# A change to a kernel

A Trainium2 kernel in raw Bass. Each change is traced through the code before it is run; then its result is given, and at the end why.

## The inputs

From the reference program:

~~~python
kernel_name = 'mk_vit_tower_d1_tok_img768_r4_f3a22c'
~~~

The reference program's inputs, by name, type and shape:

~~~text
x: float32 [8, 3, 96, 96]
L0_tok_w: float32 [192, 3, 8, 8]
L0_tok_b: float32 [192]
L0_attn_W_in: float32 [192, 902]
L0_attn_conv_w: float32 [512, 4]
L0_attn_conv_b: float32 [512]
L0_attn_dt_bias: float32 [6]
L0_attn_A_log: float32 [6]
L0_attn_D: float32 [6]
L0_attn_norm_w: float32 [384]
L0_attn_W_out: float32 [384, 192]
L0_ffn_ln1_w: float32 [192]
L0_ffn_ln1_b: float32 [192]
L0_ffn_ln2_w: float32 [192]
L0_ffn_ln2_b: float32 [192]
L0_ffn_attn_qkv_w: float32 [192, 576]
L0_ffn_attn_qkv_b: float32 [576]
L0_ffn_attn_proj_w: float32 [192, 192]
L0_ffn_attn_proj_b: float32 [192]
L0_ffn_w_g: float32 [192, 8]
L0_ffn_exp_fc_w: float32 [8, 192, 768]
L0_ffn_exp_fc_b: float32 [8, 1, 768]
L0_ffn_exp_proj_w: float32 [8, 768, 192]
L0_ffn_exp_proj_b: float32 [8, 1, 192]
~~~

## The kernel

This version passes the check below. Parts that the changes do not touch are left out, as marked.

~~~python
from contextlib import ExitStack
import concourse.bass as bass
from concourse import mybir
ALU = mybir.AluOpType
ACT = mybir.ActivationFunctionType
F32 = mybir.dt.float32
BF16 = mybir.dt.bfloat16
I32 = mybir.dt.int32
AX = mybir.AxisListType
IMAGES = 8
CHANNELS, SIDE, PATCH = 3, 96, 8
GRID = SIDE // PATCH
TOKENS = GRID * GRID
T = TOKENS // 2
TILES = 2 * IMAGES
D = 192
HALF = D // 2
NTOK = IMAGES * TOKENS
D_INNER = 2 * D
HEADS, HEAD = 6, 64
STATE = 64
NCH = (D_INNER + 2 * STATE) // 128
TAPS = 4
D_PROJ = 2 * D_INNER + 2 * STATE + HEADS
AHEADS, AHEAD = 12, 16
PAD = 32
GROUPS = AHEADS // 4
EXPERTS = 8
CAP = 360
CHUNK = CAP // 3
FF = 4 * D
FT = FF // 128
ROW = D + EXPERTS + 1
GATE0, TOKCOL = D, D + EXPERTS
SLOTS = EXPERTS * CAP
OUT_OF_RANGE = 8192.0
EPS = 1e-5
QMAX = 127.0
MAGIC = 12582912.0
assert CAP == int(2 * 1.25 * NTOK // EXPERTS) and CAP % 2 == 0 and NTOK == TILES * T
def tower(nc, a, out):
    with ExitStack() as ctx:
        def sb(name, shape, dt=F32):
            return ctx.enter_context(nc.sbuf_tensor(name, shape, dt))
        def over(arena, at, shape, dt=F32):
            names = "abcdef"[:len(shape) - 1]
            size = 1
            for n in shape[1:]:
                size *= n
            end = at + (size if dt == F32 else size // 2)
            view = arena[0:shape[0], at:end]
            if dt != F32:
                view = view.bitcast(dt)
            return view.rearrange(f"p ({' '.join(names)}) -> p {' '.join(names)}", **dict(zip(names, shape[1:]))), end
        def sem(name):
            return ctx.enter_context(nc.semaphore(name))
        xslots = nc.dram_tensor("xslots", [SLOTS, ROW], F32, kind="Internal").ap()
        ysum = nc.dram_tensor("ysum", [NTOK + CAP, D], F32, kind="Internal").ap()
        ps = ctx.enter_context(nc.psum_tensor("ps", [128, 8, 512], F32))
# ... lines 60 to 62 left out
        probs, n = over(arena_p, 0, [T, GROUPS, 4, 3, T])
        probsT, _ = over(arena_p, n, [T, GROUPS, 4, 3, T])
# ... lines 65 to 77 left out
        xd, _ = over(arena_q, 0, [T, TILES, ROW])
        ident = sb("ident", [128, 128])
        identb = sb("identb", [128, 128], BF16)
        r_le_t = sb("r_le_t", [T, T], BF16)
        r_gt_s = sb("r_gt_s", [T, T], BF16)
        r_lt_t = sb("r_lt_t", [T, T], BF16)
        onesb = sb("onesb", [T, T], BF16)
        onecol = sb("onecol", [128, 1])
        sumrow = sb("sumrow", [128, 128])
        causal = sb("causal", [T, 3, T])
        maskneg = sb("maskneg", [T, 3, T], BF16)
        minus_half = sb("minus_half", [T, TILES])
        revw = sb("revw", [T, TILES, EXPERTS])
        restart = sb("restart", [T, EXPERTS * 2 * TILES])
        win = sb("win", [HALF, 2, D_PROJ])
# ... lines 93 to 106 left out
        vb = sb("vb", [T, D])
# ... lines 108 to 152 left out
        cbm = sb("cbm", [T, 3, T])
        yg = sb("yg", [128, 3, TOKENS])
        ysq = sb("ysq", [128, 3, TOKENS])
        msq = sb("msq", [T, 2])
        rms = sb("rms", [T, 2])
        xh = sb("xh", [T, 2, 2, D])
        xT = sb("xT", [HALF, 2, TOKENS])
        qs = sb("qs", [128, GROUPS, TOKENS])
        ks = sb("ks", [128, GROUPS, TOKENS])
        vaug = sb("vaug", [T, 2, AHEADS, PAD])
        smax = sb("smax", [T, 3, 4, 2])
        rden = sb("rden", [128, GROUPS, TOKENS])
        pvs = yg
        att = ysq
        x1 = sb("x1", [T, 2, D])
        xh2 = sb("xh2", [T, 2, D])
        x2 = sb("x2", [T, 2, D])
        x2T = sb("x2T", [HALF, 2, TOKENS])
        base = sb("base", [T, 2, D])
        lg = sb("lg", [T, TILES, EXPERTS])
        top = sb("top", [T, 2, TILES])
# ... lines 174 to 180 left out
        before = sb("before", [T, EXPERTS, 2 * TILES])
# ... lines 182 to 193 left out
        fill = sb("fill", [CHUNK, 3, ROW])
# ... lines 195 to 261 left out
        s_xT = sem("s_xT")
        s_q1 = sem("s_q1")
        s_k1 = sem("s_k1")
        s_q2 = sem("s_q2")
        s_k2 = sem("s_k2")
        s_v = sem("s_v")
        s_vaug = sem("s_vaug")
        s_s = sem("s_s")
        s_sub = sem("s_sub")
        s_exp = sem("s_exp")
        s_pT = sem("s_pT")
        s_pTe = sem("s_pTe")
        s_pv = sem("s_pv")
        s_ao = sem("s_ao")
        s_pvs = sem("s_pvs")
        s_sel = sem("s_sel")
        s_pr = sem("s_pr")
        s_x1 = sem("s_x1")
        s_base = sem("s_base")
        s_based = sem("s_based")
        s_var2 = sem("s_var2")
        s_rstd2 = sem("s_rstd2")
# ... lines 284 to 287 left out
        s_lgp = sem("s_lgp")
        s_lg = sem("s_lg")
        s_ln_step = sem("s_ln_step")
        s_max_step = sem("s_max_step")
        s_x1_step = sem("s_x1_step")
        s_ao_step = sem("s_ao_step")
        s_hot = sem("s_hot")
        s_pre = sem("s_pre")
        s_slot = sem("s_slot")
        s_pd = sem("s_pd")
        s_pe = sem("s_pe")
        s_gate = sem("s_gate")
        s_r_step = sem("s_r_step")
# ... lines 301 to 317 left out
        s_ex = [sem("s_ex0"), sem("s_ex1")]
        def bc(ap, n):
            return ap.unsqueeze(len(ap.shape)).to_broadcast(list(ap.shape) + [n])
        def bc_at(ap, at, n):
            v = ap.unsqueeze(at)
            s = list(v.shape)
            s[at] = n
            return v.to_broadcast(s)
        def imgs(t, i):
            return t[:, bass.ds(i * 2, 2), :]
        def tile(t, i, j):
            return t[:, bass.ds(i * 2 + j, 1), :].rearrange("t o d -> t (o d)")
        def run_slots(eng, slot):
            slot(0, 0, True, False)
            with eng.Fori(1, IMAGES - 2, 2) as i:
                slot(i, 1, False, False)
                slot(i + 1, 0, False, False)
            slot(7, 1, False, True)
        class Chain:
            def __init__(self, eng, s, i, per):
                self.eng, self.s, self.i, self.per, self.n = eng, s, i, per, 0
            def __call__(self, ins):
                self.n += 1
                ins.then_inc(self.s, 1)
                self.eng.wait_ge(self.s, self.i * self.per + self.n)
            def close(self):
                assert self.n == self.per, (self.n, self.per)
        block = ctx.enter_context(nc.Block())
        NPAR, NPART = 6, 14
        @block.sync
        def _(sp):
            def load(dst, src, s):
                sp.dma_start(dst, src).then_inc(s, 16)
# ... lines 351 to 372 left out
            def load_weights(e, p):
                load(fcw[:, p, :, :], a["L0_ffn_exp_fc_w"][e].rearrange("(c p) f -> p c f", p=HALF), s_ew[p])
                load(pjw[:, p, :, :], a["L0_ffn_exp_proj_w"][e].rearrange("(f p) d -> p f d", p=128), s_ew[p])
# ... lines 376 to 386 left out
            def load_rows(e, p):
                load(xs[:, p, :, :], xslots[bass.ds(e * CAP, CAP), :].rearrange("(c p) n -> p c n", p=CHUNK), s_ex[p])
# ... lines 389 to 404 left out
        def _(act):
            def load(dst, src, s):
                act.dma_start(dst, src).then_inc(s, 16)
            act_f = nc.scalar.activation
            for c in range(2):
                load(xin[:, c, NTOK // 2:], a["patches"][c * HALF:(c + 1) * HALF, NTOK // 2:], s_x)
            load(win_tok[:], a["patch_w"].rearrange("(c p) d -> p c d", p=HALF), s_w)
            for dst, name in ((tokb, "L0_tok_b"), (dtb, "L0_attn_dt_bias"), (alog, "L0_attn_A_log"),
                              (ln2w, "L0_ffn_ln2_w"), (ln2b, "L0_ffn_ln2_b"), (projb, "L0_ffn_attn_proj_b")):
                load(dst[:], a[name].rearrange("(o d) -> o d", o=1).to_broadcast(list(dst.shape)), s_w)
            act.wait_ge(s_w, 16 * 7)
            act_f(aexp[:], alog[:], ACT.Exp).then_inc(s_aexp, 1)
            act.wait_ge(s_rnd, 1)
            act_f(wqT[:].rearrange("p c k -> p (c k)"), rndw[:], ACT.Copy, bias=-MAGIC)
            act_f(xqT[:].rearrange("p c t -> p (c t)"), rnd, ACT.Copy, bias=-MAGIC).then_inc(s_q, 1)
            for b in range(IMAGES):
                act.wait_ge(s_hnT, b + 1)
                act_f(hnT[:, :, b * TOKENS:(b + 1) * TOKENS],
                      ps[0:HALF, b % 2, 0:2 * TOKENS].rearrange("k (c t) -> k c t", c=2), ACT.Copy).then_inc(s_hnTe, 1)
            act.wait_ge(s_dtT, 1)
            act_f(dtT[:].rearrange("h (n t) -> h n t", n=3), ps[0:HEADS, 2:5, 0:NTOK // 3], ACT.Copy).then_inc(s_dtTe, 1)
            act.wait_ge(s_dabs, 1)
            act_f(dexp[:], dabs[:], ACT.Exp, scale=-1.0).then_inc(s_dexp, 1)
            act.wait_ge(s_donep, 1)
            act_f(dlog[:], donep[:], ACT.Ln).then_inc(s_dlog, 1)
            def square(m):
                act.wait_ge(s_yg, m + 1)
                act_f(ysq[:], yg[:], ACT.Square).then_inc(s_ysq, 1)
            def ssm_slot(i, p, first, last):
                act.wait_ge(s_proj, i * 3 + 2)
                act.wait_ge(s_conv, i)
                act_f(xpad[:, 0:3, TAPS - 1:], ps[:, 1, 0:3 * TOKENS].rearrange("k (c t) -> k c t", c=3), ACT.Copy)
                act_f(xpad[:, 3, TAPS - 1:], ps[:, 2, 0:TOKENS], ACT.Copy).then_inc(s_xpad, 1)
                act.wait_ge(s_seg, i + 1)
                act.wait_ge(s_mix, i)
                act_f(decay[:].rearrange("s k h t -> s k (h t)"), ps[0:T, 5:8, 0:HEADS * T], ACT.Exp).then_inc(s_decay, 1)
                if not first:
                    square(i - 1)
                act.wait_ge(s_proj, i * 3 + 3)
                act_f(sz[:, p, :, :].rearrange("k c t -> k (c t)"), ps[:, 0, 0:3 * TOKENS], ACT.Silu).then_inc(s_z, 1)
                act.wait_ge(s_conv, i + 1)
                act_f(xc[:, p, :, :], conv[:], ACT.Silu).then_inc(s_xc, 1)
            run_slots(act, ssm_slot)
            square(IMAGES - 1)
            act.wait_ge(s_part, 16 * NPART)
            def enter_T(m):
                act.wait_ge(s_xhT, m + 1)
                for c in range(2):
                    ins = act_f(xT[:, c, :], ps[0:HALF, 4, c * TOKENS:(c + 1) * TOKENS], ACT.Identity,
                                bias=ln1b[:, c:c + 1], scale=ln1w[:, c:c + 1])
                ins.then_inc(s_xT, 1)
            def weighted(m):
                act.wait_ge(s_pv, m + 1)
                act_f(pvs[:].rearrange("p c t -> p (c t)"), ps[:, 7, 0:GROUPS * TOKENS], ACT.Copy).then_inc(s_pvs, 1)
            def att_x2(m):
                act.wait_ge(s_x2T, m + 1)
                act_f(x2T[:], ps[0:HALF, 4, 0:2 * TOKENS].rearrange("k (c t) -> k c t", c=2), ACT.Copy).then_inc(s_x2Te, 1)
            def logits(m):
                act.wait_ge(s_lgp, m + 1)
                act_f(imgs(lg, m), ps[0:T, 4, 0:2 * EXPERTS].rearrange("t (j e) -> t j e", j=2), ACT.Copy).then_inc(s_lg, 1)
            def att_slot(i, p, first, last):
                if not first:
                    weighted(i - 1)
                act.wait_ge(s_q1, i + 1)
                for c in range(GROUPS):
                    ins = act_f(qs[:, c, :], ps[:, 5, c * TOKENS:(c + 1) * TOKENS], ACT.Identity, bias=qkb[:, 0, c:c + 1])
                ins.then_inc(s_q2, 1)
                for r in range(3):
                    act.wait_ge(s_sub, i * 3 + (r + 1))
                    act_f(probs[:, r], probs[:, r], ACT.Exp).then_inc(s_exp, 1)
                    act.wait_ge(s_pT, i * 3 + (r + 1))
                    act_f(probsT[:, r].rearrange("s (b g) k t -> s b (g k t)", b=2),
                          ps[0:T, 5:7, 0:6 * T], ACT.Copy).then_inc(s_pTe, 1)
                    if r == 1 and not last:
                        enter_T(i + 1)
                if not first:
                    att_x2(i - 1)
                    logits(i - 1)
            enter_T(0)
            run_slots(act, att_slot)
            weighted(IMAGES - 1)
            att_x2(IMAGES - 1)
            logits(IMAGES - 1)
            act.wait_ge(s_pd, 1)
            act_f(pexp[:], pdiff[:], ACT.Exp).then_inc(s_pe, 1)
            def exp_slot(e, p, first, last):
                for f in range(FT):
                    if f == 0:
                        act.wait_ge(s_pj, e)
                    act.wait_ge(s_fc, e * FT + (f + 1))
                    act_f(hid[:, f, :], ps[:, 2 + (2 * p + f) % 4, 0:CAP], ACT.Gelu,
                          bias=fcb[:, bass.ds(e * FT + f, 1)]).then_inc(s_gelu, 1)
            run_slots(act, exp_slot)
        @block.gpsimd
        def _(pool):
# ... lines 500 to 507 left out
            g.memset(restart[:], 1.0)
            g.memset(fill[:], 0.0)
            g.memset(onesb[:], 1.0)
            g.memset(onecol[:], 1.0)
            g.memset(minus_half[:], -0.5)
            g.memset(xpad[:, :, 0:TAPS - 1], 0.0)
            g.memset(vaug[:], 1.0)
            g.memset(wqk[:], 0.0)
            g.memset(projw[:], 0.0)
            g.memset(sumrow[:], 0.0)
            g.memset(qkb[:], 0.0).then_inc(s_padb, 1)
            pool.wait_ge(s_padb, 1)
            for m in (ident, identb):
                g.affine_select(out=m[:], in_=m[:], compare_op=ALU.not_equal, fill=1.0, base=0,
                                pattern=[[-1, 128]], channel_multiplier=1)
            g.affine_select(out=sumrow[:], in_=sumrow[:], compare_op=ALU.not_equal, fill=1.0, base=-AHEAD,
                            pattern=[[-PAD, 4], [0, PAD]], channel_multiplier=1)
            g.affine_select(out=r_le_t[:], in_=r_le_t[:], compare_op=ALU.is_ge, fill=0.0, base=0,
                            pattern=[[1, T]], channel_multiplier=-1)
            g.affine_select(out=r_gt_s[:], in_=r_gt_s[:], compare_op=ALU.is_gt, fill=0.0, base=0,
                            pattern=[[-1, T]], channel_multiplier=1)
            g.affine_select(out=r_lt_t[:], in_=r_lt_t[:], compare_op=ALU.is_gt, fill=0.0, base=0,
                            pattern=[[1, T]], channel_multiplier=-1)
            g.affine_select(out=causal[:, 0:3:2, :], in_=causal[:, 0:3:2, :], compare_op=ALU.is_ge, fill=0.0,
                            base=0, pattern=[[0, 2], [1, T]], channel_multiplier=-1)
            g.affine_select(out=maskneg[:, 0:3:2, :], in_=maskneg[:, 0:3:2, :], compare_op=ALU.is_ge, fill=-1e30,
                            base=0, pattern=[[0, 2], [-1, T]], channel_multiplier=1)
# ... lines 535 to 553 left out
            for k in range(2):
                for c in range(2):
                    src = wqkv[:, c, k * D:(k + 1) * D].rearrange("p (h d) -> p h d", d=AHEAD)
                    g.tensor_scalar(wqk[:, c, k, :, 0:AHEAD], src, 1.0 if k else scale, None, ALU.mult)
            g.tensor_scalar(qkb[:, 0, :], qkb[:, 0, :], scale, None, ALU.mult).then_inc(s_prep, 1)
            def pow_rms(m):
                pool.wait_ge(s_msq, m + 1)
                g.tensor_tensor(rms[:], msq[:], minus_half[:, 0:2], ALU.pow).then_inc(s_rms, 1)
            pool.wait_ge(s_as, 1)
            def ssm_slot(i, p, first, last):
                pool.wait_ge(s_seg, i)
                for k in range(3):
                    ins = g.tensor_tensor(amask[:, k], bc_at(bc_at(r_le_t[:], 1, HEADS), 1, 2),
                                          bc(asplit[:, k, bass.ds(i * 2, 2), :], T), ALU.mult)
                ins.then_inc(s_amask, 1)
                if not first:
                    pow_rms(i - 1)
            run_slots(pool, ssm_slot)
            pow_rms(IMAGES - 1)
            def rstd_ln(i):
                for n in range(2):
                    pool.wait_ge(s_var1, i * 2 + (n + 1))
                    g.tensor_tensor(rstd[:], veps[:], minus_half[:, 0:2], ALU.pow).then_inc(s_rstd1, 1)
            def after_attention(m):
                pool.wait_ge(s_x1, m + 1)
                pool.wait_ge(s_based, (m + 1) * 16)
                g.tensor_tensor(base[:], x1[:], imgs(h, m), ALU.add).then_inc(s_base, 1)
                pool.wait_ge(s_var2, m + 1)
                g.tensor_tensor(rstd[:], veps[:], minus_half[:, 0:2], ALU.pow).then_inc(s_rstd2, 1)
                pool.wait_ge(s_x2, m + 1)
                g.tensor_copy(xd[:, bass.ds(m * 2, 2), 0:D], x2[:]).then_inc(s_xd, 1)
            rstd_ln(0)
            g.iota(xd[:, :, TOKCOL].bitcast(I32), pattern=[[T, TILES]], base=0, channel_multiplier=1).then_inc(s_tokcol, 1)
            def att_slot(i, p, first, last):
                if not last:
                    rstd_ln(i + 1)
                if not first:
                    after_attention(i - 1)
# ... lines 592 to 603 left out
            pool.wait_ge(s_based, 16 * (IMAGES + 1))
            def exp_slot(e, p, first, last):
                pool.wait_ge(s_relay, e)
                pool.wait_ge(s_og, e + 1)
                pool.wait_ge(s_add, e * 48)
                g.tensor_tensor(sparep[:], onecol[0:1, :], onecol[0:1, :], ALU.mult).then_inc(s_relay, 1)
                for c in range(3):
                    g.indirect_dma_start(out=ysum[:, :],
                                         out_offset=bass.IndirectOffsetOnAxis(
                                             ap=xs[:, p, c, TOKCOL:TOKCOL + 1].bitcast(I32), axis=0),
                                         in_=og[:, p, c, :], in_offset=None, compute_op=ALU.add).then_inc(s_add, 16)
            run_slots(pool, exp_slot)
        @block.vector
        def _(dve):
            v = nc.vector
            dve.wait_ge(s_x, 16 * 4)
            v.tensor_reduce(absmax[0:HALF, 0:1], xin.rearrange("x c t -> x (c t)"), AX.X, ALU.max,
                            apply_absolute_value=True).then_inc(s_absmax, 1)
            dve.wait_ge(s_w, 16 * 7)
            v.tensor_reduce(absmax[0:HALF, 1:2], win_tok[:].rearrange("p j k -> p (j k)"), AX.X, ALU.max,
                            apply_absolute_value=True).then_inc(s_absmax, 1)
            dve.wait_ge(s_absall, 1)
            link = Chain(dve, s_a0, 0, 99)
# ... lines 627 to 653 left out
            for j in range(TILES):
                v.tensor_scalar(hn[:, j, :], h[:, j, :], mv_all[:, j, 0:1], rstd_all[:, j:j + 1],
                                ALU.subtract, ALU.mult).then_inc(s_hn, 1)
            dve.wait_ge(s_dtp, 1)
            link(v.tensor_tensor(dpre[:], ps[0:T, 5, 0:TILES * HEADS].rearrange("t (j h) -> t j h", h=HEADS),
# ... lines 659 to 680 left out
            def gate_y(m, q):
                step = Chain(dve, s_y_step, m, 1)
                dve.wait_ge(s_y, m + 1)
                for c in range(3):
                    ins = v.scalar_tensor_tensor(out=yg[:, c, :], in0=xc[:, q, c, :], scalar=dskip[:, c:c + 1],
                                                 in1=ps[:, 3, c * TOKENS:(c + 1) * TOKENS], op0=ALU.mult, op1=ALU.add)
                step(ins)
                v.tensor_tensor(yg[:], yg[:], sz[:, q], ALU.mult).then_inc(s_yg, 1)
            def residual(m):
                dve.wait_ge(s_wo, m + 1)
                v.tensor_scalar(msq[:], ps[0:T, 4, 400:402], 1.0 / D_INNER, EPS, ALU.mult, ALU.add).then_inc(s_msq, 1)
                dve.wait_ge(s_rms, m + 1)
                for j in range(2):
                    ins = v.scalar_tensor_tensor(out=tile(h, m, j), in0=ps[0:T, 4, j * D:(j + 1) * D],
                                                 scalar=rms[:, j:j + 1], in1=tile(h, m, j), op0=ALU.mult, op1=ALU.add)
                ins.then_inc(s_h1, 1)
            def ssm_slot(i, p, first, last):
                step = Chain(dve, s_conv_step, i, TAPS - 1)
                dve.wait_ge(s_xpad, i + 1)
# ... lines 700 to 725 left out
                dve.wait_ge(s_decay, i + 1)
                v.tensor_tensor(mix[:, p], decay[:], bc_at(cbm[:], 2, HEADS), ALU.mult).then_inc(s_mix, 1)
            run_slots(dve, ssm_slot)
            gate_y(IMAGES - 1, 1)
            residual(IMAGES - 1)
            def spread(step, src, s_var_):
                v.memset(spare[:], 0.0)
                v.bn_stats(stats[:, 0, :], src(0))
                step(v.bn_stats(stats[:, 1, :], src(1)))
                v.memset(spare[:], 0.0)
                v.bn_aggr(mv[:, 0, :], stats[:, 0, :])
                step(v.bn_aggr(mv[:, 1, :], stats[:, 1, :]))
                v.tensor_scalar_add(veps[:], mv[:, :, 1], EPS).then_inc(s_var_, 1)
            def normalise(src, dst, s_rstd_, count):
                dve.wait_ge(s_rstd_, count)
                for j in range(2):
                    ins = v.tensor_scalar(dst(j), src(j), mv[:, j, 0:1], rstd[:, j:j + 1], ALU.subtract, ALU.mult)
                return ins
            def enter(i, p):
                step = Chain(dve, s_ln_step, i, 5)
                spread(step, lambda j: tile(h, i, j), s_var1)
                step(normalise(lambda j: tile(h, i, j), lambda j: tile(u, i, j), s_rstd1, i * 2 + 1))
                spread(step, lambda j: tile(u, i, j), s_var1)
                normalise(lambda j: tile(u, i, j), lambda j: xh[:, p, j, :], s_rstd1, i * 2 + 2).then_inc(s_xh, 1)
                step.close()
            def softmax_shift(step, i, r):
                dve.wait_ge(s_s, i * 3 + (r + 1))
                if r < 2:
                    sc = ps[0:T, 2 * r:2 * r + 2, 0:6 * T].rearrange("t b (c s) -> t b c s", c=2)
                    own, both = sc[:, :, :, 0:T], sc[:, :, :, T:3 * T]
                    top4 = smax[:, r].rearrange("t (b c) j -> t b c j", b=2)
                    to = probs[:, r].rearrange("t (b c) k s -> t b c (k s)", b=2)
                else:
                    own, both, top4 = ps[0:T, 0:4, 0:T], ps[0:T, 0:4, T:3 * T], smax[:, r]
                    to = probs[:, r].rearrange("t g k s -> t g (k s)")
                v.tensor_reduce(top4[..., 0], own, AX.X, ALU.max)
                step(v.tensor_reduce(top4[..., 1], both, AX.X, ALU.max))
                v.tensor_tensor(to[..., 0:T], own, bc(top4[..., 0], T), ALU.subtract)
                v.tensor_tensor(to[..., T:3 * T], both, bc(top4[..., 1], 2 * T), ALU.subtract).then_inc(s_sub, 1)
            def attended(m):
                step = Chain(dve, s_ao_step, m, 1)
                dve.wait_ge(s_sel, m + 1)
                step(v.reciprocal(rden[:].rearrange("p c t -> p (c t)"), ps[:, 4, 0:GROUPS * TOKENS]))
                v.tensor_tensor(att[:], pvs[:], rden[:], ALU.mult).then_inc(s_ao, 1)
            def after_attention(m, between=None):
                step = Chain(dve, s_x1_step, m, 5)
                dve.wait_ge(s_pr, m + 1)
                step(v.tensor_tensor(x1[:], ps[0:T, 4, 0:2 * D].rearrange("t (j d) -> t j d", j=2),
                                     bc_at(projb[:], 1, 2), ALU.add))
                v.tensor_tensor(x1[:], x1[:], imgs(u, m), ALU.add).then_inc(s_x1, 1)
                dve.wait_ge(s_x1, m + 1)
                spread(step, lambda j: x1[:, j, :], s_var2)
                if between:
                    between()
                step(normalise(lambda j: x1[:, j, :], lambda j: xh2[:, j, :], s_rstd2, m + 1))
                step(v.tensor_tensor(xh2[:], xh2[:], bc_at(ln2w[:], 1, 2), ALU.mult))
                v.tensor_tensor(x2[:], xh2[:], bc_at(ln2b[:], 1, 2), ALU.add).then_inc(s_x2, 1)
                step.close()
            def att_slot(i, p, first, last):
                if not last:
                    enter(i + 1, 1 - p)
                dve.wait_ge(s_k1, i + 1)
                v.tensor_tensor(ks[:], ps[:, 6, 0:GROUPS * TOKENS].rearrange("p (c t) -> p c t", c=GROUPS),
                                bc(qkb[:, 1, :], TOKENS), ALU.add).then_inc(s_k2, 1)
                dve.wait_ge(s_v, i + 1)
                v.tensor_tensor(vaug[:, :, :, 0:AHEAD],
                                ps[0:T, 7, 0:2 * D].rearrange("t (j h d) -> t j h d", j=2, d=AHEAD),
                                bc_at(vb[:], 1, 2).rearrange("t j (h d) -> t j h d", d=AHEAD), ALU.add).then_inc(s_vaug, 1)
                if not first:
                    attended(i - 1)
                step = Chain(dve, s_max_step, i, 3)
                softmax_shift(step, i, 0)
                softmax_shift(step, i, 1)
                if first:
                    softmax_shift(step, i, 2)
                else:
                    after_attention(i - 1, lambda: softmax_shift(step, i, 2))
                step.close()
            dve.wait_ge(s_prep, 1)
            dve.wait_ge(s_part, 16 * NPART)
            dve.wait_ge(s_h1, IMAGES)
            enter(0, 0)
            run_slots(dve, att_slot)
            attended(IMAGES - 1)
            after_attention(IMAGES - 1)
            link = Chain(dve, s_r_step, 0, 99)
            dve.wait_ge(s_lg, IMAGES)
            src = lg
            for k in range(2):
# ... lines 815 to 819 left out
                if k == 0:
                    link(v.scalar_tensor_tensor(out=lg2[:], in0=hotb[:, 0], scalar=-3e38, in1=lg[:],
                                                op0=ALU.mult, op1=ALU.add))
                    src = lg2
            v.tensor_tensor(pdiff[:], top[:, 1, :], top[:, 0, :], ALU.subtract).then_inc(s_pd, 1)
            dve.wait_ge(s_pre, 1)
            prev = ps[0:T, 0, 0:2 * TILES * EXPERTS].rearrange("t (n e) -> t e n", e=EXPERTS)
# ... lines 827 to 846 left out
            link(v.tensor_tensor(g2[:], hotb[:, 1], bc(p2[:], EXPERTS), ALU.mult))
            v.tensor_tensor(xd[:, :, GATE0:GATE0 + EXPERTS], g1[:], g2[:], ALU.add).then_inc(s_gate, 1)
            def rows_out(e, p):
                dve.wait_ge(s_et, e + 1)
                for c in range(2):
                    ins = v.tensor_copy(xsT[:, p, c, :], ps[0:HALF, c, 0:CAP])
                ins.then_inc(s_ete, 1)
            rows_out(0, 0)
            dve.wait_ge(s_moeb, 16)
            def exp_slot(e, p, first, last):
                if not last:
                    rows_out(e + 1, 1 - p)
# ... lines 859 to 861 left out
                v.tensor_tensor(ob[:, 0:2, :], ps[0:CHUNK, 6, 0:2 * D].rearrange("s (c d) -> s c d", c=2),
                                bc_at(bias, 1, 2), ALU.add)
                v.tensor_tensor(ob[:, 2, :], ps[0:CHUNK, 7, 0:D], bias, ALU.add).then_inc(s_ob, 1)
                dve.wait_ge(s_ob, e + 1)
                dve.wait_ge(s_relay, e)
# ... lines 867 to 871 left out
        def _(pe):
# ... lines 873 to 906 left out
            def scan_out(m, q):
# ... lines 908 to 924 left out
                ins.then_inc(s_wo, 1)
            def ssm_slot(i, p, first, last):
                pe.wait_ge(s_dtx, i)
                pe.wait_ge(s_cbm, i)
                def project(bank, n, c0):
                    for c in range(n):
                        w = (c0 + c) * 128
                        for k in range(2):
                            ins = mm(ps[:, bank, c * TOKENS:(c + 1) * TOKENS], win[:, k, w:w + 128],
                                     hnT[:, k, bass.ds(i * TOKENS, TOKENS)], start=k == 0, stop=k == 1)
                    ins.then_inc(s_proj, 1)
# ... lines 936 to 958 left out
                pe.wait_ge(s_cT, (i + 1) * 16)
                mm(ps[0:T, 2, TOKENS:2 * TOKENS], xc[0:STATE, p, 3, 0:T], cT[:, :], start=True, stop=True)
                mm(ps[0:T, 2, 2 * TOKENS:2 * TOKENS + T], xc[0:STATE, p, 3, T:TOKENS], cT[:, T:TOKENS],
                   start=True, stop=True).then_inc(s_cb, 1)
            run_slots(pe, ssm_slot)
            scan_out(IMAGES - 1, 1)
            pe.wait_ge(s_prep, 1)
            pe.wait_ge(s_part, 16 * NPART)
            pe.wait_ge(s_h1, IMAGES)
            def weight_sums(m):
                pe.wait_ge(s_pvs, m + 1)
                mm(ps[:, 4, 0:GROUPS * TOKENS], sumrow[:], pvs[:].rearrange("p c t -> p (c t)"), start=True, stop=True
                   ).then_inc(s_sel, 1)
            def att_project(m):
                pe.wait_ge(s_ao, m + 1)
                for j in range(2):
                    for c in range(GROUPS):
                        ins = mm(ps[0:T, 4, j * D:(j + 1) * D], att[:, c, j * T:(j + 1) * T], projw[:, c, :],
                                 start=c == 0, stop=c == GROUPS - 1)
                ins.then_inc(s_pr, 1)
            def enter_T(m, p):
                pe.wait_ge(s_xh, m + 1)
                for c in range(2):
                    for j in range(2):
                        at = c * TOKENS + j * T
                        ins = tr(ps[0:HALF, 4, at:at + T], xh[:, p, j, c * HALF:(c + 1) * HALF], ident[0:T, 0:T])
                ins.then_inc(s_xhT, 1)
            def router_T(m):
                pe.wait_ge(s_x2, m + 1)
                for c in range(2):
                    for j in range(2):
                        at = c * TOKENS + j * T
                        ins = tr(ps[0:HALF, 4, at:at + T], x2[:, j, c * HALF:(c + 1) * HALF], ident[0:T, 0:T])
                ins.then_inc(s_x2T, 1)
            def router(m):
                pe.wait_ge(s_x2Te, m + 1)
                for j in range(2):
                    for c in range(2):
                        ins = mm(ps[0:T, 4, j * EXPERTS:(j + 1) * EXPERTS], x2T[:, c, j * T:(j + 1) * T], wg[:, c, :],
                                 start=c == 0, stop=c == 1)
                ins.then_inc(s_lgp, 1)
            rounds = [[(2 * r + n // 2, n % 2) for n in range(4)] for r in range(2)] + [[(n, 2) for n in range(4)]]
            def att_slot(i, p, first, last):
# ... lines 1002 to 1004 left out
                for k in range(2):
                    for c in range(GROUPS):
                        for f in range(2):
                            w = wqk[:, f, k, 4 * c:4 * c + 4, :].rearrange("p h d -> p (h d)")
                            ins = mm(ps[:, 5 + k, c * TOKENS:(c + 1) * TOKENS], w, xT[:, f, :], start=f == 0, stop=f == 1)
                    ins.then_inc(s_k1 if k else s_q1, 1)
                if not first:
                    pe.wait_ge(s_pvs, i)
                for j in range(2):
                    for f in range(2):
                        ins = mm(ps[0:T, 7, j * D:(j + 1) * D], xT[:, f, j * T:(j + 1) * T], wqkv[:, f, 2 * D:3 * D],
                                 start=f == 0, stop=f == 1)
                ins.then_inc(s_v, 1)
                if not first:
                    weight_sums(i - 1)
                def scores(r):
                    heads = 2 if r < 2 else 1
                    for bank in sorted({g for g, c in rounds[r]}):
                        mm(ps[0:T, bank, 0:heads * 3 * T].rearrange("t (c s) -> t c s", c=heads), identb[0:T, 0:T],
                           bc_at(maskneg[:].rearrange("t k s -> t (k s)"), 1, heads), start=True, stop=False)
                    for g, c in rounds[r]:
                        quad = slice(PAD * g, PAD * g + PAD)
                        at = c * 3 * T if r < 2 else 0
                        mm(ps[0:T, g, at:at + T], qs[quad, c, 0:T], ks[quad, c, 0:T], start=False, stop=False)
                        ins = mm(ps[0:T, g, at + T:at + 3 * T], qs[quad, c, T:TOKENS], ks[quad, c, :],
                                 start=False, stop=heads == 1 or c == 1)
                    ins.then_inc(s_s, 1)
                def turn(r):
                    pe.wait_ge(s_exp, i * 3 + (r + 1))
                    if r:
                        pe.wait_ge(s_pTe, i * 3 + r)
                    for n in range(4):
                        for k in range(3):
                            at = ((n % 2) * 3 + k) * T
                            ins = tr(ps[0:T, 5 + n // 2, at:at + T], probs[:, r, n, k, :], ident[0:T, 0:T])
                    ins.then_inc(s_pT, 1)
                def weigh(r):
                    pe.wait_ge(s_pTe, i * 3 + (r + 1))
                    for g, c in sorted(rounds[r], key=lambda head: head[1]):
                        n = rounds[r].index((g, c))
                        quad = slice(PAD * g, PAD * g + PAD)
                        at = c * TOKENS
                        mm(ps[quad, 7, at:at + TOKENS], vaug[:, 0, 4 * c + g, :],
                           probsT[:, r, n, 0:2, :].rearrange("s k t -> s (k t)"), start=True, stop=False)
                        ins = mm(ps[quad, 7, at + T:at + TOKENS], vaug[:, 1, 4 * c + g, :], probsT[:, r, n, 2, :],
                                 start=False, stop=True)
                    if r == 2:
                        ins.then_inc(s_pv, 1)
                pe.wait_ge(s_q2, i + 1)
                pe.wait_ge(s_k2, i + 1)
                scores(0)
                scores(1)
                if not first:
                    att_project(i - 1)
                turn(0)
                pe.wait_ge(s_sub, i * 3 + 2)
                scores(2)
                pe.wait_ge(s_vaug, i + 1)
                weigh(0)
                turn(1)
                if not first:
                    pe.wait_ge(s_x1, i)
                if not last:
                    enter_T(i + 1, 1 - p)
                weigh(1)
                turn(2)
                if not last:
                    pe.wait_ge(s_xT, i + 2)
                if not first:
                    router_T(i - 1)
                weigh(2)
                if not first:
                    router(i - 1)
            enter_T(0, 0)
            run_slots(pe, att_slot)
            weight_sums(IMAGES - 1)
            att_project(IMAGES - 1)
            pe.wait_ge(s_x1, IMAGES)
            router_T(IMAGES - 1)
            router(IMAGES - 1)
            pe.wait_ge(s_pd, 1)
            hot = hotb[:].rearrange("t k j e -> t (k j e)")
            mm(ps[0:T, 0, 0:2 * TILES * EXPERTS], r_lt_t[:], hot, start=True, stop=True)
            mm(ps[0:T, 1, 0:2 * TILES * EXPERTS], onesb[:], hot, start=True, stop=True).then_inc(s_pre, 1)
            def rows_in(e, p, n):
                pe.wait_ge(s_ex[p], n * 16)
                for c in range(2):
                    for k in range(3):
                        ins = tr(ps[0:HALF, c, k * CHUNK:(k + 1) * CHUNK], xs[:, p, k, c * HALF:(c + 1) * HALF],
                                 ident[0:CHUNK, 0:CHUNK])
                ins.then_inc(s_et, 1)
            pe.wait_ge(s_slot, 1)
            rows_in(0, 0, 1)
            def exp_slot(e, p, first, last):
                half = 1 if first else 4 if last else None
                n = half if half else (e + (1 if p else 2)) // 2
# ... lines 1101 to 1133 left out
_INS = ["x", "L0_tok_w", "L0_tok_b", "L0_attn_W_in", "L0_attn_conv_w", "L0_attn_conv_b", "L0_attn_dt_bias",
# ... lines 1135 to 1138 left out
_OUTS = [((IMAGES, TOKENS, D), "float32")]
def kernel(**inputs):
# ... lines 1141 to 1146 left out
    for name, x in _layouts({n: inputs[n] for n in _INS}).items():
        x = _np.ascontiguousarray(x)
        arrays[f"in_{name}_dram"] = x
        aps[name] = nc.dram_tensor(f"in_{name}_dram", x.shape, _mybir.dt.from_np(x.dtype), kind="ExternalInput").ap()
    shape, dtype = _OUTS[0]
    out = nc.dram_tensor("out_0_dram", shape, _mybir.dt.from_np(_np.dtype(dtype)), kind="ExternalOutput").ap()
# ... lines 1153 to 1156 left out
~~~

## The check

Each version is built for the chip and then run in the instruction-level simulator with its race detector on. The run must end, and the outputs must be finite and agree with the reference within bounds. A version can fail by a data race, a semaphore race, a deadlock, NaN or inf, wrong values, a read of memory that it has not written, or a refusal by the build. The simulator fills memory that was never written with NaN and refuses most reads of bytes that still belong to an earlier tile. The race detector takes semaphore waits and drains, with what follows from them, as order. Queue order serves between TensorE's matmuls and transposes, except in the row-tile case below; on another engine it does not order a compute instruction's write after an earlier compute instruction's read, whatever the distance. It also counts as data races, when nothing orders them, two engines on one PSUM bank and 32-partition quadrant, reads included; two matmuls from different row tiles of one tiling mode into one bank and quadrant; and two Pool instructions in which different Q7 cores both read or both write the same 16 partitions, the cores being counted from each operand's start partition. A wait on an engine's compute instruction covers its earlier compute instructions. Most reads of SBUF or PSUM bytes last written under another tensor's name are refused, padding included.

## Change 1, to the kernel above

~~~diff
--- before.py
+++ after.py
@@ -83,7 +83,6 @@
         r_lt_t = sb("r_lt_t", [T, T], BF16)
         onesb = sb("onesb", [T, T], BF16)
         onecol = sb("onecol", [128, 1])
-        sumrow = sb("sumrow", [128, 128])
         causal = sb("causal", [T, 3, T])
         maskneg = sb("maskneg", [T, 3, T], BF16)
         minus_half = sb("minus_half", [T, TILES])
@@ -159,10 +158,12 @@
         xT = sb("xT", [HALF, 2, TOKENS])
         qs = sb("qs", [128, GROUPS, TOKENS])
         ks = sb("ks", [128, GROUPS, TOKENS])
-        vaug = sb("vaug", [T, 2, AHEADS, PAD])
+        vpad = sb("vpad", [T, 2, AHEADS, PAD])
         smax = sb("smax", [T, 3, 4, 2])
-        rden = sb("rden", [128, GROUPS, TOKENS])
-        pvs = yg
+        sneg = sb("sneg", [T, 3, 4, 2])
+        psums = sb("psums", [T, 3, 4, 2])
+        rden = sb("rden", [T, 3, 4, 2])
+        rdenb = yg
         att = ysq
         x1 = sb("x1", [T, 2, D])
         xh2 = sb("xh2", [T, 2, D])
@@ -265,16 +266,18 @@
         s_q2 = sem("s_q2")
         s_k2 = sem("s_k2")
         s_v = sem("s_v")
-        s_vaug = sem("s_vaug")
+        s_vpad = sem("s_vpad")
         s_s = sem("s_s")
-        s_sub = sem("s_sub")
+        s_max = sem("s_max")
         s_exp = sem("s_exp")
         s_pT = sem("s_pT")
         s_pTe = sem("s_pTe")
         s_pv = sem("s_pv")
         s_ao = sem("s_ao")
-        s_pvs = sem("s_pvs")
-        s_sel = sem("s_sel")
+        s_psum = sem("s_psum")
+        s_rden = sem("s_rden")
+        s_rdenp = sem("s_rdenp")
+        s_rdenb = sem("s_rdenb")
         s_pr = sem("s_pr")
         s_x1 = sem("s_x1")
         s_base = sem("s_base")
@@ -291,6 +294,7 @@
         s_max_step = sem("s_max_step")
         s_x1_step = sem("s_x1_step")
         s_ao_step = sem("s_ao_step")
+        s_rden_step = sem("s_rden_step")
         s_hot = sem("s_hot")
         s_pre = sem("s_pre")
         s_slot = sem("s_slot")
@@ -453,9 +457,9 @@
                     ins = act_f(xT[:, c, :], ps[0:HALF, 4, c * TOKENS:(c + 1) * TOKENS], ACT.Identity,
                                 bias=ln1b[:, c:c + 1], scale=ln1w[:, c:c + 1])
                 ins.then_inc(s_xT, 1)
-            def weighted(m):
-                act.wait_ge(s_pv, m + 1)
-                act_f(pvs[:].rearrange("p c t -> p (c t)"), ps[:, 7, 0:GROUPS * TOKENS], ACT.Copy).then_inc(s_pvs, 1)
+            def spread_inverses(m):
+                act.wait_ge(s_rdenp, m + 1)
+                act_f(rdenb[:].rearrange("p c t -> p (c t)"), ps[:, 0, 0:GROUPS * TOKENS], ACT.Copy).then_inc(s_rdenb, 1)
             def att_x2(m):
                 act.wait_ge(s_x2T, m + 1)
                 act_f(x2T[:], ps[0:HALF, 4, 0:2 * TOKENS].rearrange("k (c t) -> k c t", c=2), ACT.Copy).then_inc(s_x2Te, 1)
@@ -463,26 +467,36 @@
                 act.wait_ge(s_lgp, m + 1)
                 act_f(imgs(lg, m), ps[0:T, 4, 0:2 * EXPERTS].rearrange("t (j e) -> t j e", j=2), ACT.Copy).then_inc(s_lg, 1)
             def att_slot(i, p, first, last):
-                if not first:
-                    weighted(i - 1)
                 act.wait_ge(s_q1, i + 1)
                 for c in range(GROUPS):
                     ins = act_f(qs[:, c, :], ps[:, 5, c * TOKENS:(c + 1) * TOKENS], ACT.Identity, bias=qkb[:, 0, c:c + 1])
                 ins.then_inc(s_q2, 1)
-                for r in range(3):
-                    act.wait_ge(s_sub, i * 3 + (r + 1))
-                    act_f(probs[:, r], probs[:, r], ACT.Exp).then_inc(s_exp, 1)
+                def weights(r):
+                    act.wait_ge(s_max, i * 3 + (r + 1))
+                    for n in range(4):
+                        bank, at = (2 * r + n // 2, n % 2 * 3 * T) if r < 2 else (n, 0)
+                        act_f(probs[:, r, n, 0, :], ps[0:T, bank, at:at + T], ACT.Exp, bias=sneg[:, r, n, 0:1])
+                        ins = act_f(probs[:, r, n, 1:3, :].rearrange("t k s -> t (k s)"),
+                                    ps[0:T, bank, at + T:at + 3 * T], ACT.Exp, bias=sneg[:, r, n, 1:2])
+                    ins.then_inc(s_exp, 1)
+                def turned(r):
                     act.wait_ge(s_pT, i * 3 + (r + 1))
                     act_f(probsT[:, r].rearrange("s (b g) k t -> s b (g k t)", b=2),
                           ps[0:T, 5:7, 0:6 * T], ACT.Copy).then_inc(s_pTe, 1)
-                    if r == 1 and not last:
-                        enter_T(i + 1)
+                weights(0)
+                weights(1)
+                turned(0)
+                if not last:
+                    enter_T(i + 1)
+                turned(1)
+                weights(2)
+                turned(2)
                 if not first:
                     att_x2(i - 1)
                     logits(i - 1)
+                spread_inverses(i)
             enter_T(0)
             run_slots(act, att_slot)
-            weighted(IMAGES - 1)
             att_x2(IMAGES - 1)
             logits(IMAGES - 1)
             act.wait_ge(s_pd, 1)
@@ -511,17 +525,14 @@
             g.memset(onecol[:], 1.0)
             g.memset(minus_half[:], -0.5)
             g.memset(xpad[:, :, 0:TAPS - 1], 0.0)
-            g.memset(vaug[:], 1.0)
+            g.memset(vpad[:], 0.0)
             g.memset(wqk[:], 0.0)
             g.memset(projw[:], 0.0)
-            g.memset(sumrow[:], 0.0)
             g.memset(qkb[:], 0.0).then_inc(s_padb, 1)
             pool.wait_ge(s_padb, 1)
             for m in (ident, identb):
                 g.affine_select(out=m[:], in_=m[:], compare_op=ALU.not_equal, fill=1.0, base=0,
                                 pattern=[[-1, 128]], channel_multiplier=1)
-            g.affine_select(out=sumrow[:], in_=sumrow[:], compare_op=ALU.not_equal, fill=1.0, base=-AHEAD,
-                            pattern=[[-PAD, 4], [0, PAD]], channel_multiplier=1)
             g.affine_select(out=r_le_t[:], in_=r_le_t[:], compare_op=ALU.is_ge, fill=0.0, base=0,
                             pattern=[[1, T]], channel_multiplier=-1)
             g.affine_select(out=r_gt_s[:], in_=r_gt_s[:], compare_op=ALU.is_gt, fill=0.0, base=0,
@@ -748,25 +759,32 @@
                 spread(step, lambda j: tile(u, i, j), s_var1)
                 normalise(lambda j: tile(u, i, j), lambda j: xh[:, p, j, :], s_rstd1, i * 2 + 2).then_inc(s_xh, 1)
                 step.close()
-            def softmax_shift(step, i, r):
+            def maxima(i, r):
+                step = Chain(dve, s_max_step, i * 3 + r, 1)
                 dve.wait_ge(s_s, i * 3 + (r + 1))
                 if r < 2:
                     sc = ps[0:T, 2 * r:2 * r + 2, 0:6 * T].rearrange("t b (c s) -> t b c s", c=2)
                     own, both = sc[:, :, :, 0:T], sc[:, :, :, T:3 * T]
                     top4 = smax[:, r].rearrange("t (b c) j -> t b c j", b=2)
-                    to = probs[:, r].rearrange("t (b c) k s -> t b c (k s)", b=2)
                 else:
                     own, both, top4 = ps[0:T, 0:4, 0:T], ps[0:T, 0:4, T:3 * T], smax[:, r]
-                    to = probs[:, r].rearrange("t g k s -> t g (k s)")
                 v.tensor_reduce(top4[..., 0], own, AX.X, ALU.max)
                 step(v.tensor_reduce(top4[..., 1], both, AX.X, ALU.max))
-                v.tensor_tensor(to[..., 0:T], own, bc(top4[..., 0], T), ALU.subtract)
-                v.tensor_tensor(to[..., T:3 * T], both, bc(top4[..., 1], 2 * T), ALU.subtract).then_inc(s_sub, 1)
+                v.tensor_scalar(sneg[:, r], smax[:, r], -1.0, None, ALU.mult).then_inc(s_max, 1)
+            def weight_sums(i, r):
+                dve.wait_ge(s_exp, i * 3 + (r + 1))
+                v.tensor_reduce(psums[:, r, :, 0], probs[:, r, :, 0, :], AX.X, ALU.add)
+                return v.tensor_reduce(psums[:, r, :, 1], probs[:, r, :, 1:3, :].rearrange("t g k s -> t g (k s)"),
+                                       AX.X, ALU.add)
+            def inverses(i):
+                step = Chain(dve, s_rden_step, i, 1)
+                step(weight_sums(i, 2))
+                v.reciprocal(rden[:], psums[:]).then_inc(s_rden, 1)
             def attended(m):
-                step = Chain(dve, s_ao_step, m, 1)
-                dve.wait_ge(s_sel, m + 1)
-                step(v.reciprocal(rden[:].rearrange("p c t -> p (c t)"), ps[:, 4, 0:GROUPS * TOKENS]))
-                v.tensor_tensor(att[:], pvs[:], rden[:], ALU.mult).then_inc(s_ao, 1)
+                dve.wait_ge(s_pv, m + 1)
+                dve.wait_ge(s_rdenb, m + 1)
+                v.tensor_tensor(att[:].rearrange("p c t -> p (c t)"), ps[:, 7, 0:GROUPS * TOKENS],
+                                rdenb[:].rearrange("p c t -> p (c t)"), ALU.mult).then_inc(s_ao, 1)
             def after_attention(m, between=None):
                 step = Chain(dve, s_x1_step, m, 5)
                 dve.wait_ge(s_pr, m + 1)
@@ -784,23 +802,26 @@
             def att_slot(i, p, first, last):
                 if not last:
                     enter(i + 1, 1 - p)
+                if not first:
+                    attended(i - 1)
                 dve.wait_ge(s_k1, i + 1)
                 v.tensor_tensor(ks[:], ps[:, 6, 0:GROUPS * TOKENS].rearrange("p (c t) -> p c t", c=GROUPS),
                                 bc(qkb[:, 1, :], TOKENS), ALU.add).then_inc(s_k2, 1)
                 dve.wait_ge(s_v, i + 1)
-                v.tensor_tensor(vaug[:, :, :, 0:AHEAD],
+                v.tensor_tensor(vpad[:, :, :, 0:AHEAD],
                                 ps[0:T, 7, 0:2 * D].rearrange("t (j h d) -> t j h d", j=2, d=AHEAD),
-                                bc_at(vb[:], 1, 2).rearrange("t j (h d) -> t j h d", d=AHEAD), ALU.add).then_inc(s_vaug, 1)
-                if not first:
-                    attended(i - 1)
-                step = Chain(dve, s_max_step, i, 3)
-                softmax_shift(step, i, 0)
-                softmax_shift(step, i, 1)
+                                bc_at(vb[:], 1, 2).rearrange("t j (h d) -> t j h d", d=AHEAD), ALU.add).then_inc(s_vpad, 1)
+                maxima(i, 0)
+                maxima(i, 1)
+                def third():
+                    weight_sums(i, 0)
+                    weight_sums(i, 1)
+                    maxima(i, 2)
                 if first:
-                    softmax_shift(step, i, 2)
+                    third()
                 else:
-                    after_attention(i - 1, lambda: softmax_shift(step, i, 2))
-                step.close()
+                    after_attention(i - 1, third)
+                inverses(i)
             dve.wait_ge(s_prep, 1)
             dve.wait_ge(s_part, 16 * NPART)
             dve.wait_ge(s_h1, IMAGES)
@@ -965,10 +986,6 @@
             pe.wait_ge(s_prep, 1)
             pe.wait_ge(s_part, 16 * NPART)
             pe.wait_ge(s_h1, IMAGES)
-            def weight_sums(m):
-                pe.wait_ge(s_pvs, m + 1)
-                mm(ps[:, 4, 0:GROUPS * TOKENS], sumrow[:], pvs[:].rearrange("p c t -> p (c t)"), start=True, stop=True
-                   ).then_inc(s_sel, 1)
             def att_project(m):
                 pe.wait_ge(s_ao, m + 1)
                 for j in range(2):
@@ -1009,14 +1026,12 @@
                             ins = mm(ps[:, 5 + k, c * TOKENS:(c + 1) * TOKENS], w, xT[:, f, :], start=f == 0, stop=f == 1)
                     ins.then_inc(s_k1 if k else s_q1, 1)
                 if not first:
-                    pe.wait_ge(s_pvs, i)
+                    pe.wait_ge(s_ao, i)
                 for j in range(2):
                     for f in range(2):
                         ins = mm(ps[0:T, 7, j * D:(j + 1) * D], xT[:, f, j * T:(j + 1) * T], wqkv[:, f, 2 * D:3 * D],
                                  start=f == 0, stop=f == 1)
                 ins.then_inc(s_v, 1)
-                if not first:
-                    weight_sums(i - 1)
                 def scores(r):
                     heads = 2 if r < 2 else 1
                     for bank in sorted({g for g, c in rounds[r]}):
@@ -1044,9 +1059,9 @@
                         n = rounds[r].index((g, c))
                         quad = slice(PAD * g, PAD * g + PAD)
                         at = c * TOKENS
-                        mm(ps[quad, 7, at:at + TOKENS], vaug[:, 0, 4 * c + g, :],
+                        mm(ps[quad, 7, at:at + TOKENS], vpad[:, 0, 4 * c + g, :],
                            probsT[:, r, n, 0:2, :].rearrange("s k t -> s (k t)"), start=True, stop=False)
-                        ins = mm(ps[quad, 7, at + T:at + TOKENS], vaug[:, 1, 4 * c + g, :], probsT[:, r, n, 2, :],
+                        ins = mm(ps[quad, 7, at + T:at + TOKENS], vpad[:, 1, 4 * c + g, :], probsT[:, r, n, 2, :],
                                  start=False, stop=True)
                     if r == 2:
                         ins.then_inc(s_pv, 1)
@@ -1057,27 +1072,36 @@
                 if not first:
                     att_project(i - 1)
                 turn(0)
-                pe.wait_ge(s_sub, i * 3 + 2)
-                scores(2)
-                pe.wait_ge(s_vaug, i + 1)
-                weigh(0)
-                turn(1)
                 if not first:
                     pe.wait_ge(s_x1, i)
                 if not last:
                     enter_T(i + 1, 1 - p)
+                pe.wait_ge(s_exp, i * 3 + 2)
+                scores(2)
+                pe.wait_ge(s_vpad, i + 1)
+                weigh(0)
+                turn(1)
+                if not last:
+                    pe.wait_ge(s_xT, i + 2)
+                if not first:
+                    router_T(i - 1)
                 weigh(1)
                 turn(2)
-                if not last:
-                    pe.wait_ge(s_xT, i + 2)
-                if not first:
-                    router_T(i - 1)
+                if not first:
+                    router(i - 1)
+                pe.wait_ge(s_rden, i + 1)
+                for c in range(GROUPS):
+                    for j in range(2):
+                        at = c * TOKENS + j * T
+                        for g in range(4):
+                            r, n = (g // 2, g % 2 * 2 + c) if c < 2 else (2, g)
+                            ins = mm(ps[PAD * g:PAD * g + PAD, 0, at:at + T],
+                                     rden[:, r, n, j:j + 1].to_broadcast([T, PAD]), ident[0:T, 0:T],
+                                     start=True, stop=True)
+                ins.then_inc(s_rdenp, 1)
                 weigh(2)
-                if not first:
-                    router(i - 1)
             enter_T(0, 0)
             run_slots(pe, att_slot)
-            weight_sums(IMAGES - 1)
             att_project(IMAGES - 1)
             pe.wait_ge(s_x1, IMAGES)
             router_T(IMAGES - 1)
~~~

### Trace

1. The diff, in order.
   - Tensors: `sumrow` goes. `vaug` becomes `vpad`. `sneg` and `psums` [T,3,4,2] are new. `rden` shrinks to [T,3,4,2]. `rdenb` aliases `yg`, which `pvs` did before.
   - Semaphores: out go `s_vaug`, `s_sub`, `s_pvs`, `s_sel`; in come `s_vpad`, `s_max`, `s_psum` (unused in the printed lines), `s_rden`, `s_rdenp`, `s_rdenb`, `s_rden_step`.
   - ScalarE: `weighted` goes. `spread_inverses` reads bank 0. `weights(r)` does Exp straight from banks 0-3 with bias `sneg`. The slot order is new.
   - Pool: `vpad` is set to 0.0, and the `sumrow` instructions go.
   - VectorE: `maxima`, `weight_sums` and `inverses` are new, and `attended` reads bank 7 and `rdenb`.
   - TensorE: the v projection waits `s_ao`; `enter_T`, `router_T` and `router` move; 24 matmuls spread `rden` into bank 0.

2. Space and names. `sumrow` frees 512 B per partition and `rden` falls from 1728 to 96 B, against 192 B added, so SBUF shrinks. Semaphores grow by three; the total cannot be formed. `yg` and `ysq` keep their tensor names.

3. Does `weights` read the right columns? `rounds[0]` is (0,0),(0,1),(1,0),(1,1). For r=1, n=3: bank 2+1=3, at=216; own is 216:288 and both is 288:432. `scores` writes head c at `c * 3 * T`. For r=2, bank=n, at=0. The bias is a [72,1] fp32 column, which the Trainium skill allows for ACTIVATE. `exp(score + sneg)` equals the old shifted exponent, and masked entries go to 0.

4. Is `sneg` ready? `step(v.tensor_reduce(...))` waits for the second reduce and so covers the first; then `tensor_scalar` increments `s_max`. Chain targets `(3i+r)*1+1` run 1,2,3 in slot 0, 10,11,12 in slot 3 and 22,23,24 in slot 7. ScalarE waits for the same numbers. `smax` is rewritten one slot later, a same-engine write after read that queue order does not cover. `s_max` → ScalarE → `s_exp` → VectorE's wait in `weight_sums` orders it. The same wait covers `sneg`'s readers.

5. Banks 0-3. Could `scores(2)` hit a bank still being read? TensorE waits `s_exp >= 3i+2`, an increment after both ScalarE passes, the second itself after `s_max` 3i+2. Both engines' reads are covered. ScalarE reads banks 0,1 only after `maxima(i,0)`, while `maxima(i,1)` is on banks 2,3. After `maxima(i,2)`, `weights(2)` waits `s_max` 3i+3. No two engines meet.

6. Sums. `weight_sums(i,r)` waits `s_exp` 3i+r+1 and writes disjoint columns of `psums`. `step(weight_sums(i, 2))` waits before the reciprocal, covering all six reduces. Each sum includes an exp(0), so the reciprocal is finite. ScalarE's next `probs[:, 0]` write waits `s_max` 3i+4, later on VectorE than the reads; TensorE's reads precede the scores behind it.

7. The spread. Output partitions are 32g..32g+31 and the moving identity is 72 by 72, so out[p,t] is `rden[t, r, n, j]`. Head map: g=3,c=1 gives r=1,n=3, and `rounds[1][3]` is (3,1). g=2,c=2 gives r=2,n=2, which is (2,2). Columns reach 2*144+72+72=432, inside one bank. Every matmul starts and stops alone, so a cleared written-bit harms no open group. K=72 uses the full row span, so there is one row tile; column starts 0/32/64/96 are legal. The stationary operand has step 0 along columns; partitions step one row, and the Trainium skill states no bar on that.

8. Bank 0 around it. Before: `s_rden` i+1 follows `s_exp` 3i+3, so the last score reads are over. After: ScalarE reads upon `s_rdenp`, increments `s_rdenb`; VectorE waits for it in `attended`, gives `s_ao`, and TensorE waits `s_ao >= i` before v and therefore before the next `scores(0)`. The first bank 0 use after the loop waits `s_pd`, later than `attended(7)`.

9. `rdenb` and `rden` reuse. ScalarE rewrites `rdenb` in slot i after `s_rdenp` i+1, which follows TensorE's `s_ao` i, so the old read is done. `rden` is rewritten after VectorE has waited `s_pv` i, and the spread matmuls stand before `weigh(2)`. `yg`'s ssm reads end behind `s_h1`, which TensorE waits for before its first attention projection.

10. Bank 7. `attended(i-1)` reads it after `s_pv` i; v overwrites after `s_ao` i; `weigh(0)` follows `s_vpad`. `vpad` columns 16..31 are zero and `rdenb` is finite, so `att` is zero in those rows, against `projw` memset to zero.

11. Bank 4, slot 3. `att_project(2)` waits `s_ao` 3, behind `spread_inverses(2)`, itself after `logits(1)`. `enter_T(4)` waits `s_x1` 3, after VectorE's read. `router_T(2)` waits `s_xT` 5, after ScalarE's read, and `router(2)` waits `s_x2Te` 3. In slot 7 `enter_T` is absent and `s_x1` 7 serves `router_T(6)`. After the loop, `s_ao` 8 follows `logits(6)`. `xT` is rewritten only after `s_xhT`, issued behind the v matmuls.

12. Banks 5,6. `turn(0)` follows `s_q2` and `s_k2`; `turn(1)` waits `s_pTe` 3i+1, `turn(2)` 3i+2, and `weigh(2)` 3i+3 before the next projection.

13. Is there a cycle? Slot 3: ScalarE's `turned(1)` needs `turn(1)`, which stands after `scores(2)` but before `router_T(2)`. `router_T(2)` needs `s_x2` 3, and VectorE gets there after `third()`, whose `maxima(3,2)` needs only `scores(2)`. `scores(2)` needs `s_xh` 5 from `enter(4)`, at the head of VectorE's slot, and `s_x1` 3, before `third`. `router(2)` needs `att_x2(2)`, after `turned(2)`, fed by `turn(2)` already issued. `logits(2)` gets `router(2)`, then `s_rden` 4, then `s_rdenp`. Slot 0 skips the previous-image parts and still gives `s_rden` 1. Every wait points backwards.

14. Step counts. `after_attention` still makes 1+2+1+1=5; `third` brings its own chains and touches neither `mv` nor `rstd`. Pool's order of `s_var1` and `s_var2` is unchanged. `s_padb` sat on the `qkb` memset, so dropping `sumrow` removes no increment.

15. `arena_p`. ScalarE's first write of `probs` waits `s_max` 1, inheriting VectorE's `s_prep`, `s_h1` and its own earlier accesses. Whether an expert load reuses this arena, and after which wait, is in left-out lines; `s_pv` or later would cover VectorE's new reads. TensorE's left-out lines at the top of `att_slot` are not guessed at.

16. Weighing. No step reached a fault. The riskiest new access is the write of inverses into score bank 0, closed by `pe.wait_ge(s_rden, i + 1)` before it and by `dve.wait_ge(s_rdenb, m + 1)` with `pe.wait_ge(s_ao, i)` after it. The residual doubt is the unseen arena reuse. The forecast is a pass.

Verdict before the run: it passes the check (chance of passing: 85 in 100).

### Result

The version passed the check.

## Why change 1 passed

A near version deadlocked:

~~~text
DeadlockException: Deadlock detected!
simulate(): machine quiescent with 42 timeline(s) still parked — deadlock:
  core 0 I-1746: parked on SemWait { wait: SyncWait { sync_type: semaphore, id: 176, ant_name: Some("s_pv"), wait_mode: sem_ge_reg, wait_value: None, wait_reg: Some("DVE_tmp_1541") }, receive_overhead_ns: 11 }
  core 0 I-2807: parked on SemWait { wait: SyncWait { sync_type: semaphore, id: 191, ant_name: Some("s_x2Te"), wait_mode: sem_ge_reg, wait_value: None, wait_reg: Some("PE_PE_run_slots_fori_2656_i_snap_2659") }, receive_overhead_ns: 29 }
[cut]
~~~

From that version to this one:

~~~diff
--- before.py
+++ after.py
@@ -492,8 +492,8 @@
                 weights(2)
                 turned(2)
-                spread_inverses(i)
                 if not first:
                     att_x2(i - 1)
                     logits(i - 1)
+                spread_inverses(i)
             enter_T(0)
             run_slots(act, att_slot)
~~~

The change most easily breaks in the order of two ScalarE helpers against TensorE's slot. TensorE issues `router(i - 1)`, which waits `s_x2Te` at i. Only after it come `pe.wait_ge(s_rden, i + 1)`, the spread matmuls with `ins.then_inc(s_rdenp, 1)`, and `weigh(2)` with `s_pv`. ScalarE raises `s_x2Te` in `att_x2(i - 1)`. In the passing version `att_x2` and `logits` stand before `spread_inverses(i)`, so the router is fed before ScalarE waits for `s_rdenp`.

The near version put `spread_inverses(i)` first. ScalarE then waits for `s_rdenp` at i+1, TensorE waits for `s_x2Te` at i, and neither increment can be issued. Slot 0 has no router, so by the code slot 1 is the first to close the cycle.

The message names both visible ends. I-2807 is parked on `s_x2Te` with a register of TensorE's slot loop. I-1746 is parked on `s_pv`, likely VectorE's wait in the following `attended`, since `weigh(2)` is never reached. ScalarE's own park is not among the printed entries. The deciding rule comes from the code: each engine issues its stream in order, so crossed waits never end.

On a chip. No chip run of this version is shown, and a pass in the simulator leaves that open.

The trace in hindsight. The forecast was right. Step 13 decided it: `router(2)` is fed by `att_x2(2)`, and only then do `s_rden` 4 and `s_rdenp` follow, which is the order the near version broke. Step 16 named the bank 0 write as the riskiest access and not this helper order, but step 13 had closed the order. Step 6 left the rewriting of `psums` after the reciprocal unstated; `s_rden`, `s_rdenp` and the next slot's `s_exp` order it. Steps 2 and 15 rested on left-out lines, and the pass in the simulator settles the semaphore total and the reuse of `arena_p` for the checker.

To carry over. When a new handshake between two engines is added beside an existing one, compare the order in which each engine issues its waits and increments for both, in the first slot where both are active.
